# A change to a kernel

A Trainium2 kernel in raw Bass. Each change is traced through the code before it is run; then its result is given, and at the end why.

## The inputs

The reference program's inputs, by name, type and shape:

~~~text
x: float32 [3125, 32]
src: int32 [100000]
dst: int32 [100000]
edge_attr_4: float32 [100000, 4]
L0_gnn_W1: float32 [64, 64]
L0_gnn_b1: float32 [64]
L0_gnn_W2: float32 [64, 128]
L0_gnn_b2: float32 [128]
L0_gnn_W3: float32 [128, 64]
L0_gnn_b3: float32 [64]
L0_gnn_W4: float32 [64, 32]
L0_gnn_b4: float32 [32]
L2_gnn_weight: float32 [32, 32]
L2_gnn_bias: float32 [32]
L3_gnn_Wl1: float32 [32, 256]
L3_gnn_Wr1: float32 [32, 256]
L3_gnn_att1: float32 [8, 32]
L3_gnn_b1: float32 [32]
L3_gnn_g1: float32 [32]
L3_gnn_be1: float32 [32]
L3_gnn_Wl2: float32 [32, 256]
L3_gnn_Wr2: float32 [32, 256]
L3_gnn_att2: float32 [8, 32]
L3_gnn_b2: float32 [32]
L3_gnn_g2: float32 [32]
L3_gnn_be2: float32 [32]
L3_gnn_Wl3: float32 [32, 256]
L3_gnn_Wr3: float32 [32, 256]
L3_gnn_att3: float32 [8, 32]
L3_gnn_b3: float32 [32]
L3_gnn_g3: float32 [32]
L3_gnn_be3: float32 [32]
~~~

## The kernel

This version passes the check below. Parts that the changes do not touch are left out, as marked.

~~~python
from contextlib import ExitStack
import numpy as np
import concourse.bass as bass
from concourse import mybir
ALU = mybir.AluOpType
ACT = mybir.ActivationFunctionType
AX = mybir.AxisListType
F32 = mybir.dt.float32
# ... lines 9 to 14 stand in the diff
E = 100000
W = -(-N // P)
LAST = N - (W - 1) * P
BLOCK = 256
BLOCKS = -(-E // BLOCK)
STEPS = -(-(BLOCKS + W - 1) // 8) * 8
SLOTS = 2 * STEPS
G = SLOTS // 8
HALF = G // 2
ROWS = 4
NO_NODE = 8191
HID = 64
H = 8
HC = H * C
LAYERS = 3
PIECES = 16
PIECE = 4
CHUNK = PIECES * PIECE
CHUNKS = SLOTS // CHUNK
Q = SLOTS // PIECES
LAG = 10
TAIL = G - 8
# ... lines 37 to 49 left out
HK = C + 1
PC = H * HK
NT = -(-(W * P) // 512)
YT = -(-2 * W // 4)
QUADS = -(-W // 4)
TURNS = [x for i in range(2) for x in [("row", 2 * i, 0), ("window", i, 0), ("row", 2 * i, 1), ("row", 2 * i, 2), ("window", i, 1),
                                       ("row", 2 * i + 1, 0), ("row", 2 * i + 1, 1), ("window", i, 2), ("row", 2 * i + 1, 2)]]
SMALL_COPIES = [[(P, 0, 512), (P, 512, 512), (P, 1024, 512), (HID, 1536, P)], [(P, 0, 512), (P, 512, 2 * P), (C, 768, P)]]
assert G % 4 == 0 and SLOTS % CHUNK == 0 and Q % 4 == 0 and G == 8 * CHUNKS
def build(nc, x, edge_blocks, L0, W_gcn, b_gcn, gat, out):
    with ExitStack() as ctx:
        def sb(name, shape, dt=F32):
            return ctx.enter_context(nc.sbuf_tensor(name, shape, dt))
        def sem(name):
            return ctx.enter_context(nc.semaphore(name))
        ps = ctx.enter_context(nc.psum_tensor("ps", [P, 8, 512], F32))
        table = nc.dram_tensor("table", [W * P, TAB], F32).ap()
        turned_dram = nc.dram_tensor("turned_dram", [G, P, 8 * P], BF16).ap()
# ... lines 68 to 73 stand in the diff
        T2 = sb("T2", [P, W, C])
        nodecol = sb("nodecol", [P, 12, W])
        acc = sb("acc", [P, W, 272])
# ... lines 77 to 83 stand in the diff
        packed2 = sb("packed2", [1, G], I32)
# ... lines 85 to 91 stand in the diff
        lanes = sb("lanes", [P, FOLD])
        below = sb("below", [P, 4])
        xT = sb("xT", [P, 2, 512])
        ident = sb("ident", [P, P])
        identb = sb("identb", [P, P], BF16)
        iota = sb("iota", [P, P])
        ones = sb("ones", [P, P])
        w1 = sb("w1", [P, P])
        w2 = sb("w2", [P, 2, P])
        w3 = sb("w3", [P, HID])
        w4 = sb("w4", [P, C])
        bcol = sb("bcol", [P, 2])
        b3row = sb("b3row", [P, HID])
        b4row = sb("b4row", [P, C])
        wg = sb("wg", [P, C])
        bgrow = sb("bgrow", [P, C])
        wcat = [sb(f"wcat{l}", [P, 2, ZC]) for l in range(LAYERS)]
        wsum = [sb(f"wsum{l}", [P, ZC]) for l in range(LAYERS)]
# ... lines 110 to 143 left out
        hotf = hot[:, :, :, :].rearrange("p b j n -> p (b j n)")
# ... lines 145 to 159 left out
        o0, o1, o2 = region0[:, :], region1[:, :], region2[:, :]
        spreads = [t.rearrange("p (q r h) -> p q r h", q=Q, r=PIECES) for t in (o0, accf[:, 0:SLOTS * H])]
        blocks_i = o1[:, 0:4 * 1024].bitcast(I32).rearrange("p (g r) -> p g r", g=4)
        blocks_f = o2[:, 0:4 * 1024].rearrange("p (g r) -> p g r", g=4)
        dstf = o1[:, 0:SLOTS]
        prevf = o1[:, SLOTS:2 * SLOTS]
        signs = accf[:, 4800:4800 + 1024]
        src = o1[:, 4 * 1024 + 2 * SLOTS:4 * 1024 + 3 * SLOTS]
        nodeslots = o1[:, 4 * 1024:4 * 1024 + 2 * SLOTS].rearrange("p (k s) -> p k s", k=2)
# ... lines 169 to 171 left out
        srchot = o1[:, 0:8 * (P + W)].bitcast(BF16).rearrange("p (r j c) -> p r j c", r=2, j=8)
        gone = o2[:, 4 * 1024:4 * 1024 + SLOTS]
        last = o2[:, 4 * 1024 + SLOTS:4 * 1024 + 2 * SLOTS]
        sltmp = xT[:, :, :].rearrange("p a b -> p (a b)")[:, 0:SLOTS]
# ... lines 176 to 185 left out
        one0 = o1[:, 2064:2064 + 4 * C].rearrange("p (b c) -> p b c", b=4)
        dline = [o1[:, 2560 + 512 * k:2560 + 512 * (k + 1)].bitcast(F16) for k in range(2)]
# ... lines 188 to 191 left out
        rows4 = [rows[:, 0, :, :], rows[:, 1, :, :]] + [o0[:, 5120 + 640 * k:5120 + 640 * (k + 1)].rearrange(
            "p (j c) -> p j c", j=8) for k in range(2)]
        parts4 = [r.rearrange("p j c -> p (j c)").bitcast(BF16).rearrange("p (j c) -> p j c", j=8) for r in rows4]
        dhot = [o2[:, 1024 * k:1024 * (k + 1)].rearrange("p (j n) -> p j n", j=8) for k in range(2)]
        picked = [o2[:, 2048 + 1792 * k:2048 + 1792 * (k + 1)].rearrange("p (j g c) -> p j g c", j=8, g=GROUPS)
                  for k in range(2)]
        found32 = o2[:, 5632:5632 + 512].rearrange("p (b j c) -> p b j c", b=2, j=8)
        IOTA, DEG, GB, DB = 5, 7, 2, (4, 6)
        h1 = o1[:, 0:512]
        h2 = o1[:, 512:1536]
        h3 = o1[:, 1536:1536 + 8 * (HID + 1)].rearrange("p (j c) -> p j c", j=8)
        prodself = o0[:, 0:4 * HC].rearrange("p (w c) -> p w c", w=4)
        tabC = o0[:, 1024:1024 + W * 48].bitcast(BF16).rearrange("p (w c) -> p w c", w=W)
        cand = o0[:, 2224:2224 + GROUPS * C].rearrange("p (g c) -> p g c", g=GROUPS)
        bt1 = [o0[:, 2560 + 1024 * k:2560 + 1024 * (k + 1)].bitcast(BF16).rearrange("p (k n e) -> p k n e", k=FOLD, n=4)
               for k in range(2)]
        rline1 = [T2[:, :, :].rearrange("p w c -> p (w c)")[:, 64 + 256 * k:320 + 256 * k].bitcast(F16) for k in range(2)]
# ... lines 209 to 214 stand in the diff
        rz = [r.rearrange("p (k c) -> p k c", k=4) for r in (o2[:, 0:2048], o0[:, 4608:6656])]
        xs = o2[:, 2048:2048 + 2 * CHUNK * HK].rearrange("p (a n j c) -> p a n j c", a=2, n=8, j=8)
        endmax = o0[:, 512:1024]
        ysum = o2[:, 0:W * HC].rearrange("p (w k) -> p w k", w=W)
        yself = o1[:, 0:W * HC].rearrange("p (w k) -> p w k", w=W)
        yT = o0
        YC = accf[:, 0:QUADS * P]
        YJ = accf[:, QUADS * P:2 * QUADS * P]
        XT, Z, LG, PB, AG, MISC = 0, 1, 3, 4, 5, 7
        def sum_bank(k, side, i):
            return Z + i if k >= TAIL and side == 1 else AG + i
        x_in, x_zeroed, zeros_made = sem("x_in"), sem("x_zeroed"), sem("zeros_made")
        exp_asked, exp_done = sem("exp_asked"), sem("exp_done")
        weights_in, weights_zeroed = sem("weights_in"), sem("weights_zeroed")
        edges_in = sem("edges_in")
        wins_read = sem("wins_read")
        dst_floated, signs_summed = sem("dst_floated"), sem("signs_summed")
        wins_spread, wins_summed = sem("wins_spread"), sem("wins_summed")
        lasts_found, lasts_spread = sem("lasts_found"), sem("lasts_spread")
        consts_made = sem("consts_made")
        weights_made = sem("weights_made")
        counts_made = sem("counts_made")
        counts_summed = sem("counts_summed")
        steps_made = sem("steps_made")
        blocks_in = sem("blocks_in")
        blocks_floated = sem("blocks_floated")
        slots_turned = sem("slots_turned")
        slots_copied = sem("slots_copied")
        flags_spread = sem("flags_spread")
        flags_turned = sem("flags_turned")
        flags_copied = sem("flags_copied")
        table_ready = sem("table_ready")
# ... lines 247 to 253 stand in the diff
        r0_in = [sem(f"r0_in{b}") for b in range(2)]
        bt0_made, one0_read, one0_picked, one0_kept = sem("bt0_made"), sem("one0_read"), sem("one0_picked"), sem("one0_kept")
        x0_made, tab0_kept = sem("x0_made"), sem("tab0_kept")
        hot_stored = [sem(f"hot_stored{b}") for b in range(2)]
# ... lines 258 to 264 stand in the diff
        heads_made, tails_turned = sem("heads_made"), sem("tails_turned")
        carry_made, cols_turned = sem("carry_made"), sem("cols_turned")
        d_made, lasts_made, e_made = sem("d_made"), sem("lasts_made"), sem("e_made")
        weight_made, fall_made, fdiag_made = sem("weight_made"), sem("fall_made"), sem("fdiag_made")
        weight_turned, lasts_turned, endmax_copied = sem("weight_turned"), sem("lasts_turned"), sem("endmax_copied")
        fall_spread = sem("fall_spread")
# ... lines 271 to 277 stand in the diff
        h2_summed, h2_made = sem("h2_summed"), sem("h2_made")
        h3_summed, h3_made = sem("h3_summed"), sem("h3_made")
        agg_summed = sem("agg_summed")
        acc_added = sem("acc_added")
        src_abs, src_hot, grp_hot = sem("src_abs"), sem("src_hot"), sem("grp_hot")
        degree_step, degree_summed = sem("degree_step"), sem("degree_summed")
        r_made, r_stored = sem("r_made"), sem("r_stored")
        r1_in = [sem(f"r1_in{b}") for b in range(2)]
        bt1_made, one_read, one_picked, one_kept = sem("bt1_made"), sem("one_read"), sem("one_picked"), sem("one_kept")
        tab_kept = sem("tab_kept")
        r_in = [sem(f"r_in{b}") for b in range(2)]
        dhot_in = [sem(f"dhot_in{b}") for b in range(2)]
        rows_in4 = [sem(f"rows_in{q}") for q in range(4)]
        bt_made, dense_read, picked_made = sem("bt_made"), sem("dense_read"), sem("picked_made")
        found_made = sem("found_made")
        dense_summed, dense_added = sem("dense_summed"), sem("dense_added")
# ... lines 294 to 299 stand in the diff
        zn_summed, zn_read = sem("zn_summed"), sem("zn_read")
        y_asked, y_folded, y_turned, y_copied, y_summed = sem("y_asked"), sem("y_folded"), sem("y_turned"), sem("y_copied"), sem("y_summed")
        bn_asked, bn_summed = sem("bn_asked"), sem("bn_summed")
        xq_turned, xq_made, squared = sem("xq_turned"), sem("xq_made"), sem("squared")
        scaled, norm_turned, x_given, tab_copied = sem("scaled"), sem("norm_turned"), sem("x_given"), sem("tab_copied")
        h3_biased, linked = sem("h3_biased"), sem("linked")
        out_stored = sem("out_stored")
        block = ctx.enter_context(nc.Block())
        n_gat = {3 + l: l for l in range(LAYERS)}
        def piece_of(g):
            return 4 * (g % 2) + g % 8 // 2
        def piece_slots(g):
            c, n = g // 8, piece_of(g)
            return [CHUNK * c + PIECE * n + j for j in range(4)] + [CHUNK * c + CHUNK // 2 + PIECE * n + j for j in range(4)]
        def rows_there(l, g):
            n = l * G + g
            return rows_in3[n % 2], 16 * sum(8 - k % 2 for k in range(n % 2, n + 1, 2))
# ... lines 317 to 325 left out
        def pool_attention(pool, l):
            pool.wait_ge(table_stored, 16 * (l + 4))
            for g in range(G):
# ... lines 329 to 332 left out
                for j, s in enumerate(piece_slots(g)[0:8 - g % 2]):
                    pool.indirect_dma_start(
                        rows[:, n % 2, j, :], None, table,
                        bass.IndirectOffsetOnAxis(ap=idx[:, s:s + 1], axis=0)).then_inc(rows_in3[n % 2], 16)
# ... lines 337 to 384 left out
        def sp_pass0(sp):
# ... lines 386 to 410 left out
            def stores_for(g):
# ... lines 412 to 415 left out
                sp.dma_start(hot_dram[g, :, :], hot[:, b, :, :].rearrange("p j n -> p (j n)")).then_inc(hot_stored[b], 16)
# ... lines 417 to 426 left out
                if g % 8 == 5:
                    sources_for(g // 8 + 2)
            for b in range(2):
                sp.wait_ge(turned_stored[b], 16 * HALF)
                sp.wait_ge(hot_stored[b], 16 * HALF)
        def sp_attention(sp, l):
            sp.wait_ge(table_stored, 16 * (l + 4))
            def rows_for(g):
                b, c, n = g % 2, g // 8, piece_of(g)
                if l * G + g >= 2:
                    sp.wait_ge(x_made, 4 * (l * G + g - 1))
                load_windows(sp, packed2, slice(g, g + 1), b)
                for half in range(2):
                    at = 512 * (n % 2)
                    sp.dma_start(turned[:, b, 512 * half:512 * (half + 1)],
                                 turned_dram[8 * c + 4 * half + n // 2, :, at:at + 512]).then_inc(halves_in[b], 16)
            def hot_for(k):
# ... lines 444 to 452 stand in the diff
                    return
                at = l * CHUNKS + c
                if at >= 2:
                    sp.wait_ge(bt1_made, FOLD * (at - 1))
                first = CHUNK * c + CHUNK // 2 + 4 * PIECE + PIECE - 1
                sp.dma_start(rline1[at % 2].rearrange("p (n e) -> p n e", n=4),
                             r_dram.rearrange("a (f e) -> (a f) e", f=2)[first:first + 13:4, :].partition_broadcast(P)
                             ).then_inc(r1_in[at % 2], 16)
            numbers_for(0)
            rows_for(0)
            rows_for(1)
            numbers_for(1)
            for u in range(G + LAG):
                if u % 8 == 5:
                    numbers_for(u // 8 + 2)
                if u + 2 < G:
                    rows_for(u + 2)
# ... lines 470 to 558 left out
        def act_pass0(act):
            for s in range(G + 1):
                if s > 0:
                    act.wait_ge(h1_summed, s)
                    act.activation(h1, ps[:, 4, :], ACT.Relu, bias=bcol[:, 0:1]).then_inc(h1_made, 1)
                    act.wait_ge(h2_summed, s)
                    act.activation(h2, ps[:, 5:7, :].rearrange("p k c -> p (k c)"), ACT.Relu, bias=bcol[:, 1:2]
                                   ).then_inc(h2_made, 1)
                if s < G:
                    act.wait_ge(x0_made, 4 * (s + 1))
                    act.activation(xT[:, s % 2, :], ps[:, 0, :], ACT.Copy).then_inc(xT_copied, 1)
        def act_attention(act, l):
            def keep(g):
                act.wait_ge(*rows_there(l, g))
                n = 8 - g % 2
                act.activation(xs[:, (g // 8) % 2, g % 8, 0:n, 0:C], rows[:, (l * G + g) % 2, 0:n, 0:C], ACT.Copy).then_inc(xs_kept, 1)
            def turn(g):
                act.wait_ge(x_made, 4 * (l * G + g + 1))
                act.activation(xT[:, g % 2, :], ps[:, XT, :], ACT.Copy).then_inc(xt_ready, 1)
            def leaky(g, t):
                act.wait_ge(z_summed, 4 * (l * G + g) + 2 * t + 2)
                if g >= 2:
# ... lines 581 to 594 stand in the diff
                phase, done = u % 8, u // 8 - 1
                if phase == 0 and 0 <= done < CHUNKS:
                    act.wait_ge(l_summed, 4 * (l * G + 8 * done + 8))
                    act.activation(lg, ps[:, LG, :], ACT.Copy).then_inc(lg_copied, 1)
                if phase == 2 and 0 <= done < CHUNKS:
                    act.wait_ge(lasts_turned, l * CHUNKS + done + 1)
# ... lines 601 to 613 stand in the diff
                    act.wait_ge(e_made, l * CHUNKS + done + 1)
                    act.activation(fall[:, :], fall[:, :], ACT.Exp).then_inc(fall_made, 1)
# ... lines 616 to 621 stand in the diff
                if g >= 2:
                    act.wait_ge(degree_step, g - 1)
                for j in range(8):
                    last_ = act.activation(srchot[:, b, j, 0:P], iota[:, :], ACT.Abs, bias=src_b[:, 8 * g + j:8 * g + j + 1])
                last_.then_inc(src_abs, 1)
                act.wait_ge(src_abs, g + 1)
                act.activation(srchot[:, b, :, 0:P], srchot[:, b, :, 0:P], ACT.Relu, bias=ones[:, 0:1], scale=-1.0
                               ).then_inc(src_hot, 1)
        def act_small(act, n):
            act.wait_ge(small_turned, n + 1)
            for rows_, k, c in SMALL_COPIES[n]:
                act.activation(nodeT[0:rows_, k:k + c], ps[0:rows_, k // 512, k % 512:k % 512 + c], ACT.Copy
                               ).then_inc(small_copied, 1)
        def act_table(act, n):
            act.wait_ge(x_given, n)
            act.activation(tab[:, :, 0:C], (T1[:, :, :] if n < 3 else X[:, :, :]), ACT.Copy).then_inc(tab_copied, 1)
        def act_root(act, n):
# ... lines 639 to 641 left out
        def _(act):
# ... lines 643 to 652 left out
            for g in range(4):
                ns = min(P, STEPS - P * g)
                act.wait_ge(slots_turned, 4 + g + 1)
                for r, to in enumerate((prevf, nextf)):
                    for hf in range(2):
                        k = 2 * r + hf
                        act.activation(to.rearrange("p (s f) -> p s f", f=2)[:, P * g:P * g + ns, hf],
                                       ps[:, 2 * g + 1, k * P:k * P + ns], ACT.Copy).then_inc(slots_copied, 1)
            act.wait_ge(lasts_found, 1)
            for q in range(PIECE):
                act.activation(spreads[1].rearrange("p (c q) r h -> p c q r h", c=CHUNKS)[:, :, q, :, :],
                               last.rearrange("p (c r q) -> p c q r", c=CHUNKS, r=PIECES)[:, :, q, :].unsqueeze(3).broadcast_to(
                                   [P, CHUNKS, PIECES, H]), ACT.Copy, scale=-BIG).then_inc(lasts_spread, 1)
            for n in range(2 * Q // 4):
# ... lines 667 to 669 left out
                act.activation(tile[:, 4 * k:4 * k + 4, :].rearrange("p g e -> p (g e)"), ps[:, n % 8, :], ACT.Copy
# ... lines 671 to 684 left out
            for to, of in ((XQ[:, 0:512], ps[:, 2, :]), (XQ[:, 512:768], ps[:, 3, 0:256]), (XQ[0:C, 768:896], ps[0:C, 3, 256:384])):
                act.activation(to, of, ACT.Copy).then_inc(xq_made, 1)
            for l in range(LAYERS):
# ... lines 688 to 692 left out
                for n in range(YT):
                    c = min(4, 2 * W - 4 * n) * P
                    act.wait_ge(y_turned, l * YT + n + 1)
                    act.activation(yT[:, 512 * n:512 * n + c], ps[:, 1 + n % 6, 0:c], ACT.Copy).then_inc(y_copied, 1)
# ... lines 697 to 706 left out
        def pe_pass0(pe):
# ... lines 708 to 718 left out
            def rows_in(g):
# ... lines 720 to 725 left out
                for kind, j, s in TURNS:
                    for side in range(2):
# ... lines 728 to 732 left out
                        elif 4 * side + j < 7:
# ... lines 734 to 736 left out
                        elif s == 0:
# ... lines 738 to 756 left out
            def sums(g):
# ... lines 758 to 760 left out
                for j in range(8):
                    k = j // 2
                    mm = pe.matmul(ps[:, 2, k * (HID + 1):(k + 1) * (HID + 1)], hot[:, g % 2, j, :], h3[:, j, :],
# ... lines 764 to 849 left out
        def pe_attention(pe, l):
            def rows_in(g):
# ... lines 852 to 858 left out
                for kind, j, s in TURNS:
                    for side in range(2):
# ... lines 861 to 867 left out
                        elif at < 7 or g % 2 == 0:
# ... lines 869 to 873 left out
                        elif s == 0:
# ... lines 875 to 905 left out
                pe.wait_ge(bt1_made, FOLD * (at + 1))
                if l * G + g > 1:
                    pe.wait_ge(one_picked, (l * G + g) // 2)
                for k in range(FOLD):
                    cols = len(range(k, W, FOLD)) * C
                    for s in range(3):
                        mm = pe.matmul(ps[:, AG, 272:272 + cols], bt1[at % 2][:, k, m, :],
                                       tabC[:, k::FOLD, s * C:(s + 1) * C], start=(k == 0 and s == 0),
                                       stop=(k == FOLD - 1 and s == 2), skip_group_check=True)
                mm.then_inc(one_read, 1)
            def self_sums(i):
                if i > 0:
                    pe.wait_ge(zn_read, l * W + 4 * i)
                for q in range(min(4, W - 4 * i)):
                    pe.matmul(ps[:, 4 + q, 0:ZC], XQ[q * C:(q + 1) * C, i * P:(i + 1) * P], wsum[l][q * C:(q + 1) * C, :],
                              start=True, stop=True).then_inc(zn_summed, 1)
            def sums_half(k, side):
# ... lines 923 to 929 stand in the diff
                    if of_bank > 0 and not (k == TAIL and side == 1):
                        pe.wait_ge(att_added, of_bank)
# ... lines 932 to 939 stand in the diff
            pe.wait_ge(tab_kept, l + 1)
            rows_in(0)
            read_one(1)
            for u in range(G + LAG):
                phase, done, k = u % 8, u // 8 - 1, u - LAG
                at = l * CHUNKS + done
                ends = 0 <= done < CHUNKS
                if u < G:
                    z_half(u, 0)
                if phase == 1 and ends:
                    pe.wait_ge(carry_made, at + 1)
                    for m in range(2):
                        pe.transpose(ps[:, MISC, m:m + 1], staterow[0:1, m, :], ident[0:1, 0:1]).then_inc(cols_turned, 1)
                if u < QUADS:
                    pe.wait_ge(one_picked, (l * G + u + 3) // 2)
                    self_sums(u)
                if u >= 8 and u % 2 == 0 and u + 3 < G:
# ... lines 957 to 963 left out
                if phase == 2 and ends and done > 0:
# ... lines 965 to 973 left out
                if phase == 0 and ends:
                    pe.wait_ge(heads_made, at + 1)
                    for m, col in enumerate((upto[:, 511:512], anyF[:, done:done + 1], most_[:, 0:1],
                                             anyR[:, done:done + 1])):
# ... lines 978 to 980 left out
                if phase == 1 and ends:
                    pe.wait_ge(weight_made, at + 1)
                    if at > 0:
                        pe.wait_ge(px_made, 2 * (l * G + 8 * done))
# ... lines 985 to 992 left out
                if phase == 1 and ends:
# ... lines 994 to 1021 left out
        def pe_attention_out(pe, l):
# ... lines 1023 to 1031 left out
            for n in range(YT):
# ... lines 1033 to 1039 left out
                for k in range(4 * n, min(4 * n + 4, 2 * W)):
                    w, t = k // 2, k % 2
                    to = ps[:, 1 + n % 6, (k % 4) * P:(k % 4 + 1) * P]
                    if folded:
                        mm = pe.transpose(to, ysum[:, w, t * P:(t + 1) * P], ident[:, :])
                    else:
                        for part in (ysum, yself):
                            mm = pe.matmul(to, part[:, w, t * P:(t + 1) * P], ident[:, :], start=(part is ysum),
                                           stop=(part is yself))
# ... lines 1049 to 1112 left out
        def _(v):
# ... lines 1114 to 1138 left out
            def layernorm(of):
# ... lines 1140 to 1142 left out
                tt(T2[:, :, :], of, wide(mean, C), ALU.subtract)
# ... lines 1144 to 1148 left out
            def give_table(of, first=False):
# ... lines 1150 to 1155 left out
                tt(T2[:, :, :], of, hi, ALU.subtract)
                cp(mid, T2[:, :, :])
                tt(lo, T2[:, :, :], mid, ALU.subtract)
# ... lines 1159 to 1179 left out
            ends, starts, shift, incr = (win[:, k, :] for k in range(6, 10))
# ... lines 1181 to 1190 left out
            tt(steps[:, 0:W], blk1[:, 1:W + 1], blk0[:, 0:W], ALU.subtract)
# ... lines 1192 to 1194 left out
            link(v.tensor_tensor_scan(ends[:, 0:W], ones[:, 0:W], steps[:, 0:W], 0.0, ALU.mult, ALU.add))
            link(v.memset(starts[:, 0:1], 0.0))
            cp(starts[:, 1:W + 1], ends[:, 0:W])
            tt(shift, blk0, starts, ALU.subtract)
            tt(incr[:, 0:W], shift[:, 1:W + 1], shift[:, 0:W], ALU.subtract)
            tt(cmp4, wide(step4, W), down(ends[:, 0:W], 4), ALU.is_ge)
# ... lines 1201 to 1236 left out
            for r, to in enumerate((src, dstf)):
                for g in range(4):
                    ns = min(P, STEPS - P * g)
                    v.wait_ge(slots_turned, g + 1)
                    for hf in range(2):
                        k = r * 2 + hf
                        cp(to.rearrange("p (s f) -> p s f", f=2)[:, P * g:P * g + ns, hf], ps[:, 2 * g, k * P:k * P + ns])
# ... lines 1244 to 1251 left out
            to = spreads[0].rearrange("p (c q) r h -> p c q r h", c=CHUNKS)
            for q in range(PIECE):
                ts(to[:, :, q, :, :], of[:, :, q, :].unsqueeze(3).broadcast_to([P, CHUNKS, PIECES, H]), -BIG, None, ALU.mult)
# ... lines 1255 to 1259 left out
            ts(gone, valid, 1.0, BIG, ALU.subtract, ALU.mult)
# ... lines 1261 to 1266 left out
            for q in (1, 3):
                at = w1[q * C:(q + 1) * C, (q // 2) * HID:(q // 2 + 1) * HID]
                tt(at, at, w1less[q * C:(q + 1) * C, :], ALU.subtract)
# ... lines 1270 to 1293 left out
            def hot0(g):
# ... lines 1295 to 1300 left out
                v.tensor_tensor(hot[:, b, :, :], wide(dloc[:, 8 * g:8 * g + 8], P), down(ps[:, 3, 0:P], 8),
# ... lines 1302 to 1339 left out
            def prepare0(n):
# ... lines 1341 to 1347 left out
                if n == 2:
                    stt(src_b, src_a, float(P), src, ALU.mult, ALU.subtract)
# ... lines 1350 to 1367 left out
                if 26 <= n < 26 + 4 * LAYERS:
                    l, part = (n - 26) // 4, (n - 26) % 4
                    if part == 0:
                        stt(tmp2, wcat[l][:, :, 0:HC], 0.2, down(attrow[l][:, :], 2), ALU.mult, ALU.mult)
                    if part == 1:
# ... lines 1373 to 1376 left out
                    if part == 2:
                        for k in range(2):
                            tt(wsum[l][:, 0:HC], wsum[l][:, 0:HC], wcat[l][:, k, 0:HC], ALU.add)
                    if part == 3:
# ... lines 1381 to 1383 left out
                if 40 <= n < 40 + CHUNKS:
                    c = n - 40
                    for f, to in ((newF, anyF), (newR, anyR)):
                        link(v.tensor_reduce(to[:, c:c + 1], f[:, 4 * c:4 * c + 4, :].rearrange("p q e -> p (q e)"),
# ... lines 1388 to 1558 left out
            def pick_one(l, g):
                at = (l * G + g) // 2
                v.wait_ge(one_read, at + 1)
                if at > 0:
                    v.wait_ge(one_kept, at)
                v.tensor_tensor(cand, ps[:, AG, 272:272 + GROUPS * C].rearrange("p (g c) -> p g c", g=GROUPS),
                                wide(spanhot[:, g // 2, :], C), ALU.mult).then_inc(one_picked, 1)
                v.wait_ge(one_picked, at + 1)
                v.tensor_reduce(xs[:, (g // 8) % 2, g % 8, 7, 0:C], cand.rearrange("p g c -> p c g"), AX.X, ALU.add
                                ).then_inc(one_kept, 1)
            def attention(l):
                def found(k):
                    code = v.value_load(packed2[0:1, k:k + 1], min_val=0, max_val=(1 << 20) - 1)
                    return [window_of(v, code, i) for i in range(4)]
                def weigh(k, side):
                    n = piece_of(k)
                    if k % 8 == 0:
                        v.wait_ge(weight_turned, l * CHUNKS + k // 8 + 1)
# ... lines 1577 to 1587 stand in the diff
                        v.wait_ge(xs_kept, l * G + k + 1)
                        if k % 2 == 1:
                            v.wait_ge(one_kept, (l * G + k) // 2 + 1)
                    to = px[k % 2][:, j:j + 2, 0:PC].rearrange("p j (h k) -> p j h k", k=HK)
                    at = ps[:, PB, :].rearrange("p (j a r) -> p a j r", j=4, a=2)[:, side, 2 * i:2 * i + 2, H * n:H * n + H]
                    made = v.tensor_tensor(to, at.unsqueeze(3).broadcast_to([P, 2, H, HK]),
                                           xs[:, (k // 8) % 2, k % 8, j:j + 2, :].unsqueeze(2).broadcast_to([P, 2, H, HK]),
                                           ALU.mult)
                    if i == 1:
                        made.then_inc(px_made, 1)
                def add_one(k, side, i, windows):
                    m = 4 * (l * G + k) + 2 * side + i
                    at = acc[:, bass.ds(windows[2 * side + i], 1), 0:PC + H].rearrange("p a c -> p (a c)")
                    v.wait_ge(att_summed, m + 1)
                    v.wait_ge(att_added, m)
                    v.tensor_tensor(at, at, ps[:, sum_bank(k, side, i), 0:PC + H], ALU.add).then_inc(att_added, 1)
                def add(k, side, windows):
                    for i in range(2):
# ... lines 1606 to 1629 left out
                    else:
                        link(v.memset(ahead[:, 0, :, 0:1], -BIG))
                    v.sem_inc(carry_made, 1)
                def settle(c):
                    at = l * CHUNKS + c
                    v.wait_ge(cols_turned, 2 * at + 2)
                    cp(carrycol[:, :], ps[:, MISC, 0:2])
                    link(scan_ahead(c, carrycol[:, 0:1]))
                    link(scan_back(c, carrycol[:, 1:2]))
                    v.tensor_tensor(weight, lg, most_, ALU.subtract).then_inc(d_made, 1)
                    v.wait_ge(lasts_turned, at)
                    v.scalar_tensor_tensor(lasts, newR[:, 4 * c:4 * c + 4, :].rearrange("p q e -> p (q e)"), -1.0, most_,
                                           ALU.is_lt, ALU.mult).then_inc(lasts_made, 1)
                    tt(fall[:, :], carrycol[0:H, 0:1], most_[0:H, 0:1], ALU.subtract)
                    v.tensor_scalar(fall[:, :], fall[:, :], 0.0, first_old[0:H, c:c + 1], ALU.min, ALU.mult).then_inc(e_made, 1)
                for u in range(8, G + LAG):
                    phase, c, k = u % 8, u // 8 - 1, u - LAG
# ... lines 1647 to 1652 stand in the diff
                    windows = found(k) if 0 <= k < G else None
                    if phase == 2 and ends and c > 0:
                        at = acc[:, bass.ds(windows[0], 1), 0:PC].rearrange("p a (h k) -> p (a h) k", k=HK)
                        v.wait_ge(att_added, 4 * (l * G + k))
                        link(v.tensor_tensor(at, at, fscale[:, :].unsqueeze(2).broadcast_to([P, H, HK]), ALU.mult))
                    def pick():
                        if u % 2 == 0 and u + 3 < G:
                            pick_one(l, u + 3)
                    if phase in (3, 4) and u // 8 + 1 < CHUNKS:
                        for q in range(2):
                            stationary_one(l, u // 8 + 1, 2 * (phase - 3) + q)
                    if phase == 0 and ends:
                        if k + 1 >= 0 and k + 1 < G:
                            weigh(k + 1, 0)
                        v.wait_ge(lg_copied, l * CHUNKS + c + 1)
                        link(scan_ahead(c, -BIG))
# ... lines 1669 to 1680 stand in the diff
                        pick()
                        v.wait_ge(fall_made, l * CHUNKS + c + 1)
                        v.scalar_tensor_tensor(fdiag[:, :], ident[0:H, 0:H], fall[:, 0:1], ident[0:H, 0:H],
                                               ALU.mult, ALU.subtract).then_inc(fdiag_made, 1)
                        if windows:
                            add(k, 1, windows)
                        weigh(k + 1, 0)
                        weigh(k + 1, 1)
                    elif k >= TAIL:
                        for side in range(2):
                            for i in range(2):
                                if k + 1 < G:
                                    weigh_two(k + 1, side, i)
                                add_one(k, side, i, windows)
                    else:
                        if 0 <= k + 1 < G:
# ... lines 1697 to 1707 stand in the diff
                give_table(X[:, :, :])
                v.tensor_copy(tabC, tabparts[:, :, 2 * C:5 * C]).then_inc(tab_kept, 1)
                for k in range(FOLD):
                    stationary_one(l, 0, k)
                pick_one(l, 1)
                for i in range(8):
                    if i in (3, 4):
                        for k in range(2):
                            stationary_one(l, 1, 2 * (i - 3) + k)
                    n = min(4, W - 4 * i)
                    for q in range(n):
                        v.wait_ge(zn_summed, l * W + 4 * i + q + 1)
                        stt(prodself[:, q, :], ps[:, 4 + q, 0:HC], 0.0, attrow[l][:, :], ALU.max, ALU.mult)
                        link(v.tensor_copy(lself[:, 4 * i + q, :], ps[:, 4 + q, HC:ZC]))
                        v.sem_inc(zn_read, 1)
                    if n > 0:
                        link(v.tensor_reduce(selfsum[:, 0:n, :].rearrange("p w h -> p (w h)"),
# ... lines 1725 to 1729 left out
                link(v.memset(xs[:, :, :, :, C:HK], 1.0))
# ... lines 1731 to 1733 left out
                tt(a, acc[:, :, PC:PC + H], wide(empty[:, :], H), ALU.add)
                tt(m, a, lself[:, :, :], ALU.max)
                tt(s0, a, m, ALU.subtract)
                tt(s1, lself[:, :, :], m, ALU.subtract)
                v.sem_inc(exp_asked, 1)
                v.wait_ge(exp_done, l + 1)
                sums4 = acc[:, :, 0:PC].rearrange("p w (h k) -> p w h k", k=HK)
# ... lines 1741 to 1760 left out
                for k, (p_, a, b) in enumerate(sizes):
                    to = YC[0:p_, a:b]
# ... lines 1763 to 1765 left out
                    if l < LAYERS - 1:
                        ts(to, of, chan[l][0:p_, 0:1], None, ALU.add)
                        stt(to, to, 0.01, to, ALU.mult, ALU.max)
                        tt(to, to, XQ[0:p_, a:b], ALU.add)
                    else:
                        stt(to, of, chan[l][0:p_, 0:1], XQ[0:p_, a:b], ALU.add, ALU.add)
# ... lines 1772 to 1824 left out
~~~

## The check

Each version is built for the chip and then run in the instruction-level simulator with its race detector on. The run must end, and the outputs must be finite and agree with the reference within bounds. A version can fail by a data race, a semaphore race, a deadlock, NaN or inf, wrong values, a read of memory that it has not written, or a refusal by the build. The simulator fills memory that was never written with NaN and refuses most reads of bytes that still belong to an earlier tile.

## Change 1, to the kernel above

~~~diff
--- before.py
+++ after.py
@@ -9,6 +9,7 @@
 BF16 = mybir.dt.bfloat16
 I32 = mybir.dt.int32
 F16 = mybir.dt.float16
+F32R = mybir.dt.float32r
 P = 128
 N = 3125
 C = 32
@@ -68,6 +69,13 @@
         d_dram = nc.dram_tensor("d_dram", [STEPS, BLOCK], F16).ap()
         r_dram = nc.dram_tensor("r_dram", [STEPS, BLOCK], F16).ap()
         hot_dram = nc.dram_tensor("hot_dram", [G, P, 8 * P], F32).ap()
+        hot = sb("hot", [P, 2, 8, P])
+        hot_at = nc.sbuf_base - 4 * 2 * 8 * P
+        region1 = sb("region1", [P, SLOTS * H])
+        region1_at = nc.sbuf_base - 4 * SLOTS * H
+        hotr = nc.alloc_sbuf_tensor_at("hotr", [P, 2, 8, P], F32R, offset=hot_at)
+        pxh = nc.alloc_sbuf_tensor_at("pxh", [P, 2, 4, 272], F32R, offset=region1_at)
+        pxl = nc.alloc_sbuf_tensor_at("pxl", [P, 2, 4, 272], F32R, offset=region1_at + 4 * 8 * 272)
         X = sb("X", [P, W, C])
         XQ = sb("XQ", [P, QUADS * P])
         T1 = XQ[:, 0:W * C].rearrange("p (w c) -> p w c", c=C)
@@ -77,7 +85,6 @@
         idx = sb("idx", [P, SLOTS], I32)
         dloc = sb("dloc", [P, SLOTS])
         region0 = sb("region0", [P, SLOTS * H])
-        region1 = sb("region1", [P, SLOTS * H])
         region2 = sb("region2", [P, SLOTS * H])
         newF = sb("newF", [P, Q, P], BF16)
         newR = sb("newR", [P, Q, P], BF16)
@@ -85,7 +92,6 @@
         packed = sb("packed", [1, G], I32)
         rows = sb("rows", [P, 3, 8, TAB])
         x0_dram = nc.dram_tensor("x0_dram", [P, W * C], F32).ap()
-        hot = sb("hot", [P, 2, 8, P])
         turned = sb("turned", [P, 2, 8 * P], BF16)
         xwin = sb("xwin", [P, 2, 4, 3 * C], BF16)
         gmask = sb("gmask", [P, 2, 8, GROUPS])
@@ -209,6 +215,7 @@
         hotb = o1[:, 2560:3584].bitcast(BF16).rearrange("p (b j n) -> p b j n", b=2, j=8)
         rowparts = [rows[:, b, :, :].rearrange("p j c -> p (j c)").bitcast(BF16).rearrange("p (j c) -> p j c", j=8)
                     for b in range(3)]
+        pxh32, pxf = (o1[:, k * 8 * 272:(k + 1) * 8 * 272].rearrange("p (a j c) -> p a j c", a=2, j=4) for k in range(2))
         px = [o1[:, k * 8 * 272:(k + 1) * 8 * 272].rearrange("p (j c) -> p j c", j=8) for k in range(2)]
         lg, upto, most_, weight = (o1[:, 4352 + 512 * k:4352 + 512 * (k + 1)] for k in range(4))
         lasts = o0[:, 0:512]
@@ -247,7 +254,7 @@
         table_stored = sem("table_stored")
         idx_made = sem("idx_made")
         gathered = [sem(f"gathered{b}") for b in range(3)]
-        rows_in3 = [sem(f"rows_in3_{b}") for b in range(3)]
+        rows_in3 = [sem(f"rows_in3_{b}") for b in range(2)]
         x0_stored, x0_in = sem("x0_stored"), sem("x0_in")
         hot_made = sem("hot_made")
         d_in = [sem(f"d_in{b}") for b in range(2)]
@@ -258,7 +265,6 @@
         hot_in = [sem(f"hot_in{q}") for q in range(2)]
         firsts_made, firsts_spread = sem("firsts_made"), sem("firsts_spread")
         acc_zeroed = sem("acc_zeroed")
-        att_spread = sem("att_spread")
         halves_in = [sem(f"halves_in{b}") for b in range(2)]
         x_made, xt_ready, xs_kept = sem("x_made"), sem("xt_ready"), sem("xs_kept")
         rz_made, l_summed, lg_copied = sem("rz_made"), sem("l_summed"), sem("lg_copied")
@@ -271,7 +277,6 @@
         pm_made, att_summed, att_added = sem("pm_made"), sem("att_summed"), sem("att_added")
         turned_made = sem("turned_made")
         turned_stored = [sem(f"turned_stored{b}") for b in range(2)]
-        turned_in = [sem(f"turned_in{b}") for b in range(2)]
         xwin_in = [sem(f"xwin_in{b}") for b in range(2)]
         xT_copied = sem("xT_copied")
         h1_summed, h1_made = sem("h1_summed"), sem("h1_made")
@@ -294,6 +299,7 @@
         plain_hot, plain_summed, plain_added = sem("plain_hot"), sem("plain_summed"), sem("plain_added")
         z_summed = sem("z_summed")
         px_made = sem("px_made")
+        wx_made, ph_made, fl_made = sem("wx_made"), sem("ph_made"), sem("fl_made")
         root_asked, root_done = sem("root_asked"), sem("root_done")
         small_asked, small_turned, small_copied = sem("small_asked"), sem("small_turned"), sem("small_copied")
         small_summed = sem("small_summed")
@@ -444,9 +450,10 @@
                 b, c, n = k % 2, k // 8, piece_of(k)
                 if k >= 2:
                     sp.wait_ge(att_summed, 4 * (l * G + k - 1))
+                to = hotr[:, b, :, :].bitcast(F32) if k < TAIL else hot[:, b, :, :]
                 for half in range(2):
                     at = 512 * (n % 2)
-                    sp.dma_start(hot[:, b, 4 * half:4 * half + 4, :].rearrange("p j n -> p (j n)"),
+                    sp.dma_start(to[:, 4 * half:4 * half + 4, :].rearrange("p j n -> p (j n)"),
                                  hot_dram[8 * c + 4 * half + n // 2, :, at:at + 512]).then_inc(hot_in[b], 16)
             def numbers_for(c):
                 if c >= CHUNKS:
@@ -581,14 +588,23 @@
                     act.wait_ge(l_summed, 4 * (l * G + 2 * (g // 2)))
                 for side in range(2):
                     act.activation(rz[g % 2][:, 2 * t + side, :], ps[:, Z + side, :], ACT.Relu).then_inc(rz_made, 1)
+            def ends_of(k):
+                n = piece_of(k)
+                return endmax.rearrange("p (j a r) -> p a j r", j=4, a=2)[:, :, :, H * n:H * n + H]
             def weights_of(k):
-                n = piece_of(k)
-                if k >= 2:
-                    act.wait_ge(att_summed, 4 * (l * G + k - 1))
-                to = px[k % 2].rearrange("p (a j) c -> p a j c", a=2)
-                act.activation(to[:, :, :, PC:PC + H],
-                               endmax.rearrange("p (j a r) -> p a j r", j=4, a=2)[:, :, :, H * n:H * n + H],
-                               ACT.Copy).then_inc(pm_made, 1)
+                if l * G + k > 0:
+                    act.wait_ge(att_summed, 4 * (l * G + (k - 1 if k > TAIL else k)))
+                to = px[k % 2].rearrange("p (a j) c -> p a j c", a=2) if k >= TAIL else pxh[:, :, :, :]
+                act.activation(to[:, :, :, PC:PC + H], ends_of(k), ACT.Copy).then_inc(pm_made, 2)
+            def ends_half(k, side):
+                act.wait_ge(att_summed, 4 * (l * G + k - 1) + 2 * side + 2)
+                act.activation(pxf[:, side, :, PC:PC + H], ends_of(k)[:, side, :, :], ACT.Copy).then_inc(pm_made, 1)
+            def high_half(k, side):
+                n = PC if k % 8 == 0 else PC + H
+                act.wait_ge(wx_made, 2 * (l * TAIL + k) + side + 1)
+                if k % 8 != 0:
+                    act.wait_ge(pm_made, 2 * (l * G + k) + side + 1)
+                act.activation(pxh[:, side, :, 0:n], pxf[:, side, :, 0:n], ACT.Copy).then_inc(ph_made, 1)
             keep(0)
             turn(0)
             for u in range(G + LAG):
@@ -601,13 +617,22 @@
                     act.activation(endmax, ps[:, MISC, :], ACT.Copy).then_inc(endmax_copied, 1)
                     act.wait_ge(endmax_copied, l * CHUNKS + done + 1)
                     weights_of(8 * done)
+                    if 8 * done < TAIL:
+                        high_half(8 * done, 0)
                 if u < G:
                     leaky(u, 0)
+                if phase == 2 and 0 <= done < CHUNKS and 8 * done < TAIL:
+                    high_half(8 * done, 1)
                 k = u + 1 - LAG
-                if 0 <= k < G and k % 8 != 0:
+                split = 0 <= k < TAIL and k % 8 != 0
+                if split:
+                    ends_half(k, 0)
+                elif TAIL < k < G:
                     weights_of(k)
                 if u < G:
                     leaky(u, 1)
+                if split:
+                    high_half(k, 0)
                 if phase == 1 and 0 <= done < CHUNKS:
                     act.wait_ge(d_made, l * CHUNKS + done + 1)
                     act.activation(weight, weight, ACT.Exp).then_inc(weight_made, 1)
@@ -616,6 +641,9 @@
                 if u + 1 < G:
                     keep(u + 1)
                     turn(u + 1)
+                if split:
+                    ends_half(k, 1)
+                    high_half(k, 1)
         def act_degree(act):
             for g in range(G):
                 b = g % 2
@@ -923,7 +951,10 @@
                 b = k % 2
                 if side == 0:
                     pe.wait_ge(hot_in[b], 32 * (l * HALF + k // 2 + 1))
-                    pe.wait_ge(pm_made, l * G + k + 1)
+                    if k < TAIL and k % 8 == 0:
+                        pe.wait_ge(fl_made, l * (CHUNKS - 1) + k // 8 + 1)
+                    elif k >= TAIL:
+                        pe.wait_ge(pm_made, 2 * (l * G + k) + 2)
                 pe.wait_ge(px_made, 2 * (l * G + k) + side + 1)
                 for i in range(2):
                     of_bank = 4 * (l * G + k) + 2 * side + i - (3 if k > TAIL else 1)
@@ -932,8 +963,14 @@
                     if side == 1 and i == 0:
                         pe.wait_ge(one_picked, (l * G + min(k + LAG + 4, G)) // 2)
                     for j in range(2):
-                        mm = pe.matmul(ps[:, sum_bank(k, side, i), 0:PC + H], hot[:, b, 4 * side + 2 * i + j, :],
-                                       px[b][:, 4 * side + 2 * i + j, :], start=(j == 0), stop=(j == 1))
+                        if k >= TAIL:
+                            mm = pe.matmul(ps[:, sum_bank(k, side, i), 0:PC + H], hot[:, b, 4 * side + 2 * i + j, :],
+                                           px[b][:, 4 * side + 2 * i + j, :], start=(j == 0), stop=(j == 1))
+                        else:
+                            for part in (pxh, pxl):
+                                mm = pe.matmul(ps[:, sum_bank(k, side, i), 0:PC + H], hotr[:, b, 4 * side + 2 * i + j, :],
+                                               part[:, side, 2 * i + j, :], start=(j == 0 and part is pxh),
+                                               stop=(j == 1 and part is pxl))
                     mm.then_inc(att_summed, 1)
             pe.wait_ge(table_ready, 4 + l)
             pe.wait_ge(xq_made, 3 + 2 * l)
@@ -1577,11 +1614,25 @@
                     v.wait_ge(xs_kept, l * G + k + 1)
                     if k % 2 == 1:
                         v.wait_ge(one_kept, (l * G + k) // 2 + 1)
-                    to = px[k % 2][:, 4 * side:4 * side + 4, 0:PC].rearrange("p j (h k) -> p j h k", k=HK)
+                    if k < TAIL and l * G + k > 0:
+                        v.wait_ge(att_summed, 4 * (l * G + k - 1) + 2 * side + 2)
+                    to = pxf[:, side, :, 0:PC] if k < TAIL else px[k % 2][:, 4 * side:4 * side + 4, 0:PC]
+                    to = to.rearrange("p j (h k) -> p j h k", k=HK)
                     at = ps[:, PB, :].rearrange("p (j a r) -> p a j r", j=4, a=2)[:, side, :, H * n:H * n + H]
                     v.tensor_tensor(to, at.unsqueeze(3).broadcast_to([P, 4, H, HK]),
                                     xs[:, (k // 8) % 2, k % 8, 4 * side:4 * side + 4, :].unsqueeze(2).broadcast_to([P, 4, H, HK]),
-                                    ALU.mult).then_inc(px_made, 1)
+                                    ALU.mult).then_inc(wx_made if k < TAIL else px_made, 1)
+                def low_half(k, side):
+                    n = PC if k % 8 == 0 else PC + H
+                    v.wait_ge(ph_made, 2 * (l * TAIL + k) + side + 1)
+                    v.tensor_tensor(pxl[:, side, :, 0:n], pxf[:, side, :, 0:n], pxh32[:, side, :, 0:n], ALU.subtract
+                                    ).then_inc(px_made, 1)
+                def low_ends(k):
+                    n = piece_of(k)
+                    v.wait_ge(pm_made, 2 * (l * G + k) + 2)
+                    v.tensor_tensor(pxl[:, :, :, PC:PC + H],
+                                    endmax.rearrange("p (j a r) -> p a j r", j=4, a=2)[:, :, :, H * n:H * n + H],
+                                    pxh32[:, :, :, PC:PC + H], ALU.subtract).then_inc(fl_made, 1)
                 def weigh_two(k, side, i):
                     n, j = piece_of(k), 4 * side + 2 * i
                     if i == 0:
@@ -1647,6 +1698,10 @@
                     ends = 0 <= c < CHUNKS
                     if phase == 1 and ends:
                         settle(c)
+                    if phase == 2 and ends and k < TAIL:
+                        low_half(k, 0)
+                        low_ends(k)
+                        low_half(k, 1)
                     if phase == 2 and ends and c > 0:
                         v.wait_ge(fall_spread, l * (CHUNKS - 1) + c)
                         ts(fscale[:, :], ps[:, MISC, 0:H], first_hot[:, c:c + 1], 1.0, ALU.mult, ALU.add)
@@ -1669,12 +1724,16 @@
                         scan_back(c, -BIG).then_inc(heads_made, 1)
                         if windows:
                             add(k, 0, windows)
+                        if 0 <= k + 1 < G:
+                            low_half(k + 1, 0)
                         pick()
                         if 0 <= k + 1 < G:
                             weigh(k + 1, 1)
                         exchange(c)
                         if windows:
                             add(k, 1, windows)
+                        if 0 <= k + 1 < G:
+                            low_half(k + 1, 1)
                     elif phase == 1 and ends:
                         if windows:
                             add(k, 0, windows)
@@ -1697,11 +1756,15 @@
                             weigh(k + 1, 0)
                         if windows:
                             add(k, 0, windows)
+                        if 0 <= k + 1 < G:
+                            low_half(k + 1, 0)
                         pick()
                         if 0 <= k + 1 < G:
                             weigh(k + 1, 1)
                         if windows:
                             add(k, 1, windows)
+                        if 0 <= k + 1 < G:
+                            low_half(k + 1, 1)
             sizes = ((P, 0, 512), (P, 512, 768), (C, 768, 768 + LAST))
             selfsum = T2f[:, 0:4 * H].rearrange("p (w h) -> p w h", w=4)
             for l in range(LAYERS):
~~~

### Trace

1. Hunks in order.
 - F32R is added. `hot` (8192 B per partition) and `region1` (26624 B) move earlier. `hotr`, `pxh`, `pxl` are laid over them at computed offsets.
 - `pxh32` and `pxf` are F32 views of `o1`.
 - `rows_in3` shrinks to two semaphores; `att_spread` and `turned_in` go; `wx_made`, `ph_made`, `fl_made` come.
 - `hot_for` loads through `hotr` for k < TAIL.
 - ACT: `weights_of` waits and counts differently; `ends_half` and `high_half` are new.
 - PE: `sums_half` waits differently and does high and low F32R products for k < TAIL.
 - DVE: `weigh` writes `pxf`; `low_half` and `low_ends` are new, called in the phase 0, phase 2 and ordinary branches.

2. Constants: W = 25, BLOCKS = 391, STEPS = 416, SLOTS = 832, G = 104, CHUNKS = 13, TAIL = 96, HK = 33, PC = 264, PC + H = 272.

3. Do the overlays land right? `hot` is 2·8·128·4 = 8192 B and `hot_at` subtracts 4·2·8·128 = 8192. `region1` is 832·8·4 = 26624 B, and the same is subtracted. `pxl` starts 4·8·272 = 8704 B in; `pxh` has 2·4·272 = 2176 floats = 8704 B. `pxl` ends at float 4352, where `lg` begins. `pxh32` is bytes of `pxh`, `pxf` of `pxl`. The placement holds if `sbuf_base` is the end of the last allocation, as the subtraction assumes. The footprint stays: the tensors are moved, not added.

4. Removed semaphores: `rows_there` and the gather use `n % 2`, so two suffice in printed lines. No printed line uses `att_spread` or `turned_in`; remaining uses would be in left-out lines.

5. Counts per layer. `pm_made`: `weights_of` adds 2 for k = 0, 8, ..., 96 and 97..103; `ends_half` adds 1 per side otherwise: 2 per k. `high_half` waits 2·(lG+k)+side+1, which fits. `wx_made` and `ph_made`: 2 per k < 96, waits use l·TAIL. `fl_made`: k = 0, 8, ..., 88 is 12 = CHUNKS − 1. `px_made`: two from `low_half` below 96, two from `weigh(96)`, two from `weigh_two` above. All agree.

6. Is every `low_half` called exactly once? The phase 1 branch weighs k+1 = u − 9, a multiple of 8; its low halves come at phase 2 with k = u − 10, the same group (u = 9 weighs 0, u = 10 lowers 0). At u = 105, `weigh(96)` takes the px path and u = 106 fails `k < TAIL`. Phase 0 at u = 8 has k+1 = −1, guarded; at u = 104 it is 95. The ordinary branch never reaches k+1 = 96, as k = 95 is in phase 1.

7. Overwrite of `pxf` while PE reads `pxl`? `weigh(k, side)` waits `4 * (l * G + k - 1) + 2 * side + 2`: side 0 needs two sums of k − 1, side 1 all four. `ends_half` has the same wait. `high_half` follows `wx_made`, so `pxh` is free too. At the switch, `weigh(96)` follows `add(95, 1)`, which waits for all of group 95; `weights_of(96)` waits 4·(lG+96). `weigh_two(97)` writes px[1], the `pxl` bytes, after that.

8. In-place subtraction. `low_half` reads `pxf` and `pxh32` and writes `pxl` over `pxf`, element for element. ACT's read of `pxf` finished at `ph_made`. DVE's own write of `pxf` is ordered through `wx_made` then `ph_made`; ACT's ends through `pm_made`. For k % 8 == 0 only 264 columns are subtracted; `low_ends` fills 264..271 after `pm_made`, and PE waits `fl_made`. No column is unwritten.

9. `endmax` now has a DVE reader, `low_ends`. The next overwrite by ACT is eight turns later, after `fl_made` reached PE and `att_summed` came back to ACT in `ends_half`. Ordered.

10. Values: `hotr` holds 0/1; `pxh` is the rounded value; `pxl` the remainder, rounded once more. Start is set only for j == 0 with `pxh`, so four products add in one group. The precision is better than one F32R product and ought to satisfy the bounds.

11. Operands: the DMA target `hotr[...].bitcast(F32)` keeps source and destination F32, so no cast arises on the SP queue; the Trainium skill (DMA: Bandwidth & Descriptors) ties casts, a float32r destination included, to GpSimd. `pxh` and `pxl` are written as F32R by ACT and DVE. Whether the builder accepts a DMA-written `hotr` as F32R stationary data the Trainium skill does not say.

12. Deadlock in an ordinary turn, u = k + 10? DVE: `weigh(k+1,0)` needs sums(k,0); these need `px_made` of (k,0), made the turn before, and `att_added` up to 4k, also made. Then `add(k,0)`, then `low_half(k+1,0)`, which needs ACT past `leaky(u,1)`, hence PE's second z half of u. Then `pick`, which sums(k,1) needs. So PE must issue sums(k,0) and the z half (u,1) before sums(k,1). `weigh(k+1,1)` needs sums(k,1): `att_added` 4k+2 is given by `add(k,0)`, and `pick` precedes. `low_half(k+1,1)` needs ACT past `turn(u+1)`, that is PE's `rows_in(u+1)`, with no printed need of a later DVE step.

13. Phase 0 is tighter: `weigh(k+1, 0)` comes before `scan_back(c, -BIG).then_inc(heads_made, 1)` and now waits for sums(k,0), while PE has `pe.wait_ge(heads_made, at + 1)`. If sums(k,0) were issued after that wait, both would stall. The calls of `sums_half` are left out (957 to 963, 965 to 973, 978 to 980, 985 to 992 or 994 to 1021). One hint: ACT makes `weight` after `leaky(u,1)`, and PE waits `weight_made` in a printed line, so the second z half lies before that line. For sums(k,0) no printed line decides.

14. Phase 2: `low_half(k,1)` needs `high_half(8*done, 1)`, after `leaky(u, 0)`, hence only PE's first call `z_half(u, 0)`. `wx_made` came at phase 1. No cycle. ACT's `ends_half(k+1,0)` then waits for sums(k,0), which needs `px_made` and `fl_made` from this turn's start; it holds up `leaky(u,1)`, harmless unless PE needs that half before sums(k,0).

15. PE's reuse of bank PB waits `px_made` 2·(lG+8·done): `low_half(8·done−1, 1)`, later than the `weigh` that reads PB, finished at DVE's phase 0. Still sufficient.

16. Weighing: printed counts, columns and buffer guards all agree. The riskiest new access is `weigh` writing `pxf` over the single `pxl` buffer, closed by the `att_summed` wait of `4 * (l * G + k - 1) + 2 * side + 2`. The remaining doubt is the unseen place of `sums_half` against the `heads_made` wait (a hang), and then the builder's view of `hotr`. The forecast is a pass.

Verdict before the run: it passes the check (chance of passing: 66 in 100).

### Result

The version read memory that it had not written, or went out of bounds.

~~~text
RuntimeError: Attempt to read data for sbuf tensor region1 (id: 7) accessed memory that's potentially conflicting with
  - pxh_50 (line 77, 
~~~

## Trying a fix

The message, cut after "line 77, ", refuses a read through `region1` (id 7) of bytes that conflict with `pxh`. Bytes belong to the tensor through which they were last written. `high_half` writes `pxh`, columns 0 to 263 for k = 0. After `ph_made`, `low_half` reads these bytes as `pxh32`. But the change builds `pxh32` from `o1`, which is `region1`, at floats 0 to 2175: the same address, another owner. `low_ends` has the same slip. A repair must read the rounded value through `pxh` itself, bitcast to F32, as `hot_for` does with `hotr`. Mending the definition mends both readers. `pxf` can stay: `weigh` and `ends_half` write it through `region1`, `high_half` and `low_half` read it so, and the product reads `pxl` only after `pxl` is written.

~~~diff
--- before.py
+++ after.py
@@ -216,5 +216,6 @@
         rowparts = [rows[:, b, :, :].rearrange("p j c -> p (j c)").bitcast(BF16).rearrange("p (j c) -> p j c", j=8)
                     for b in range(3)]
-        pxh32, pxf = (o1[:, k * 8 * 272:(k + 1) * 8 * 272].rearrange("p (a j c) -> p a j c", a=2, j=4) for k in range(2))
+        pxh32 = pxh[:, :, :, :].bitcast(F32)
+        pxf = o1[:, 8 * 272:2 * 8 * 272].rearrange("p (a j c) -> p a j c", a=2, j=4)
         px = [o1[:, k * 8 * 272:(k + 1) * 8 * 272].rearrange("p (j c) -> p j c", j=8) for k in range(2)]
         lg, upto, most_, weight = (o1[:, 4352 + 512 * k:4352 + 512 * (k + 1)] for k in range(4))
~~~

Both subtractions now read the bytes of `pxh` through their writer, with the same addresses, shape and F32 values, so no count, wait or space total moves. From k = 96 on, `px` is written and read through `region1` alone. The first fault stopped the run near the first group, so it may hide another: the place of `sums_half` against `heads_made`, or a left-out read of an overlaid tensor. The forecast leans to a pass. Chance of passing: 75 in 100.

The patched version passed the check.

The run confirms that reading `pxh` under its own name cures the fault for the check; it was not run on a chip. The two `ALU.subtract` reads touch the same bytes in the same order, so no order is added and no part of the change is lost. The patched program does the same work at the same addresses; the patch only quiets the check. That the first fault stopped the run "near the first group" is inferred, as no message names the instruction. The printed code shows no further place to mend.

## Why change 1 failed

The deciding rule is the check's refusal of a read of bytes that still belong to another tensor. The text of the check words it for an earlier tile; the message applies it to the SBUF tensors `region1` and `pxh`. Before the change each use of these bytes in the attention sums went through `px`, a view of `region1`. `weights_of` and `weigh` wrote it and the matmul read it under that one name, so the rule was met.

`low_ends` reads the end columns that `weights_of` wrote under `pxh`, and `pm_made` already ordered that read, as `ph_made` ordered those of `low_half`. The repair corrects the name and hides no race. By the code's offsets the bytes read are the right ones.

On a chip. Only the checker objects to this; by the code and the pages no harm to the result on a chip follows (not run).

The trace in hindsight. Step 3 is right on the addresses but stopped short: "`pxh32` is bytes of `pxh`, `pxf` of `pxl`. The placement holds". Equal addresses were taken as enough, and the name under which each access goes was not compared. Step 8 repeated this: it named `pxh32` as an input of `low_half`, argued from the order of the accesses alone and closed with "No column is unwritten", which is true of the bytes but leaves the name out. Step 16 ranked the risks wrongly: it named `weigh` writing `pxf` as the riskiest new access and left only a hang and `hotr` as doubts, so its forecast of a pass was false.

The printed code gave a hint. The change itself observes the rule elsewhere: `hot_for` writes `hotr[:, b, :, :].bitcast(F32)` where `hotr` is read, and `hot` only from `TAIL` on.

The hang left open in step 13 and the doubt about `hotr` in step 11 concern lines that the patched version keeps, and it passed the check. The recounted sizes and semaphore counts stand.

To carry over. Where a change lays a second SBUF tensor over another's bytes, list for each read the tensor name of the last write to those bytes. For most reads equal addresses and a correct semaphore do not satisfy this checker; such a read must go through the writer's tensor, bitcast if the dtype differs.
